# Row-tiled, interleaved gate and centring matmuls around the look-ahead transpose in the late loop of the compact path

A Trainium2 kernel in Tile, reviewed for correctness before it was run.

## The reference

~~~python
import numpy as np
import jax
import jax.numpy as jnp
def _softmax(x, axis=-1):
    return jax.nn.softmax(x, axis=axis)
def _gelu(x):
    return jax.nn.gelu(x, approximate=True)
def _silu(x):
    return jax.nn.silu(x)
def _sigmoid(x):
    return jax.nn.sigmoid(x)
def _layernorm(x, axis=-1, eps=1e-5):
    m = jnp.mean(x, axis=axis, keepdims=True)
    v = jnp.var(x, axis=axis, keepdims=True)
    return (x - m) / jnp.sqrt(v + eps)
def _scatter_add(tgt, idx, src, axis=0):
    return tgt.at[idx].add(src)
def _segment_sum(src, seg, n):
    return jax.ops.segment_sum(src, seg, n)
kernel_name = 'mk_conv_preact_d2_conv_nhwc64_2f6f09'
def setup_inputs(seed: int = 0):
    np.random.seed(seed)
    _w = jnp.asarray
    def _rec_inputs():
        import jax
        import jax.numpy as jnp
        _gk = jax.random.key(seed)
        x = -0.0003929 + 0.9999 * jax.random.normal(jax.random.fold_in(_gk, 1), (1, 512, 512, 64), jnp.float32)
        return x
    x = _rec_inputs()
    def _L0_conv_setup():
        import jax, jax.numpy as jnp
        import numpy as np
        B, L, D, H = (1, 512, 64, 64)
        EPS = 1e-05
        def _ln(x, w, b):
            mu = jnp.mean(x, axis=-1, keepdims=True)
            var = jnp.var(x, axis=-1, keepdims=True)
            return (x - mu) * jax.lax.rsqrt(var + EPS) * w + b
        key = jax.random.key(seed)
        ks = jax.random.split(key, 16)
        s = 0.02
        return {'x': jax.random.normal(ks[0], (B, L, L, D), dtype=jnp.float32), 'sequence_mask': jax.random.randint(ks[1], (B, L), 0, 2, dtype=jnp.int32), 'norm_w': jnp.ones((D,), jnp.float32), 'norm_b': jnp.zeros((D,), jnp.float32), 'left_w': jax.random.normal(ks[2], (D, H), jnp.float32) * s, 'left_b': jnp.zeros((H,), jnp.float32), 'right_w': jax.random.normal(ks[3], (D, H), jnp.float32) * s, 'right_b': jnp.zeros((H,), jnp.float32), 'lgate_w': jax.random.normal(ks[4], (D, H), jnp.float32) * s, 'lgate_b': jnp.ones((H,), jnp.float32), 'rgate_w': jax.random.normal(ks[5], (D, H), jnp.float32) * s, 'rgate_b': jnp.ones((H,), jnp.float32), 'ogate_w': jax.random.normal(ks[6], (D, D), jnp.float32) * s, 'ogate_b': jnp.ones((D,), jnp.float32), 'onorm_w': jnp.ones((H,), jnp.float32), 'onorm_b': jnp.zeros((H,), jnp.float32), 'out_w': jax.random.normal(ks[7], (H, D), jnp.float32) * s, 'out_b': jnp.zeros((D,), jnp.float32)}
    _L0_conv_all = _L0_conv_setup()
    _L0_conv_in = {k: v for k, v in _L0_conv_all.items() if k in ('sequence_mask', 'norm_w', 'norm_b', 'left_w', 'left_b', 'right_w', 'right_b', 'lgate_w', 'lgate_b', 'rgate_w', 'rgate_b', 'ogate_w', 'ogate_b', 'onorm_w', 'onorm_b', 'out_w', 'out_b', )}
    del _L0_conv_all
    def _L1_conv_setup():
        import jax, jax.numpy as jnp
        import numpy as np
        MODES = 12
        IN_C = 64
        OUT_C = 64
        key = jax.random.key(seed)
        k1, k2, k3 = jax.random.split(key, 3)
        x = jax.random.normal(k1, (8, 256, 256, IN_C), dtype=jnp.float32)
        w_real = jax.random.normal(k2, (IN_C, OUT_C, MODES, MODES), dtype=jnp.float32) * 0.01
        w_imag = jax.random.normal(k3, (IN_C, OUT_C, MODES, MODES), dtype=jnp.float32) * 0.01
        return {'x': x, 'w_real': w_real, 'w_imag': w_imag}
    _L1_conv_all = _L1_conv_setup()
    _L1_conv_in = {k: v for k, v in _L1_conv_all.items() if k in ('w_real', 'w_imag', )}
    del _L1_conv_all
    return {
        "x": x,
        "L0_conv_sequence_mask": _L0_conv_in["sequence_mask"],
        "L0_conv_norm_w": _L0_conv_in["norm_w"],
        "L0_conv_norm_b": _L0_conv_in["norm_b"],
        "L0_conv_left_w": _L0_conv_in["left_w"],
        "L0_conv_left_b": _L0_conv_in["left_b"],
        "L0_conv_right_w": _L0_conv_in["right_w"],
        "L0_conv_right_b": _L0_conv_in["right_b"],
        "L0_conv_lgate_w": _L0_conv_in["lgate_w"],
        "L0_conv_lgate_b": _L0_conv_in["lgate_b"],
        "L0_conv_rgate_w": _L0_conv_in["rgate_w"],
        "L0_conv_rgate_b": _L0_conv_in["rgate_b"],
        "L0_conv_ogate_w": _L0_conv_in["ogate_w"],
        "L0_conv_ogate_b": _L0_conv_in["ogate_b"],
        "L0_conv_onorm_w": _L0_conv_in["onorm_w"],
        "L0_conv_onorm_b": _L0_conv_in["onorm_b"],
        "L0_conv_out_w": _L0_conv_in["out_w"],
        "L0_conv_out_b": _L0_conv_in["out_b"],
        "L1_conv_w_real": _L1_conv_in["w_real"],
        "L1_conv_w_imag": _L1_conv_in["w_imag"],
    }
def reference(x, L0_conv_sequence_mask, L0_conv_norm_w, L0_conv_norm_b, L0_conv_left_w, L0_conv_left_b, L0_conv_right_w, L0_conv_right_b, L0_conv_lgate_w, L0_conv_lgate_b, L0_conv_rgate_w, L0_conv_rgate_b, L0_conv_ogate_w, L0_conv_ogate_b, L0_conv_onorm_w, L0_conv_onorm_b, L0_conv_out_w, L0_conv_out_b, L1_conv_w_real, L1_conv_w_imag):
    import jax
    import jax.numpy as jnp
    def _L0_conv_ref(x, sequence_mask, norm_w, norm_b, left_w, left_b, right_w, right_b, lgate_w, lgate_b, rgate_w, rgate_b, ogate_w, ogate_b, onorm_w, onorm_b, out_w, out_b):
        import jax, jax.numpy as jnp
        import numpy as np
        B, L, D, H = (1, 512, 64, 64)
        EPS = 1e-05
        def _ln(x, w, b):
            mu = jnp.mean(x, axis=-1, keepdims=True)
            var = jnp.var(x, axis=-1, keepdims=True)
            return (x - mu) * jax.lax.rsqrt(var + EPS) * w + b
        xn = _ln(x, norm_w, norm_b)
        left = xn @ left_w + left_b
        right = xn @ right_w + right_b
        m = sequence_mask.astype(xn.dtype)
        mask = (m[:, :, None] * m[:, None, :])[..., None]
        left = left * mask
        right = right * mask
        left = left * jax.nn.sigmoid(xn @ lgate_w + lgate_b)
        right = right * jax.nn.sigmoid(xn @ rgate_w + rgate_b)
        out_gate = jax.nn.sigmoid(xn @ ogate_w + ogate_b)
        out = jnp.einsum('bkjd,bkid->bijd', left, right)
        out = _ln(out, onorm_w, onorm_b)
        out = out @ out_w + out_b
        return out * out_gate
    def _L1_conv_ref(x, w_real, w_imag):
        import jax, jax.numpy as jnp
        import numpy as np
        MODES = 12
        IN_C = 64
        OUT_C = 64
        xc = jnp.transpose(x, (0, 3, 1, 2)).astype(jnp.complex64)
        x_ft = jnp.fft.fft2(xc, axes=(-2, -1))
        x_ft = x_ft[:, :, :MODES, :MODES]
        w = w_real + 1j * w_imag
        out_ft = jnp.einsum('bcmn,comn->bomn', x_ft, w)
        B = x.shape[0]
        H, W = (x.shape[1], x.shape[2])
        out_full = jnp.zeros((B, OUT_C, H, W), dtype=jnp.complex64)
        out_full = out_full.at[:, :, :MODES, :MODES].set(out_ft)
        out = jnp.fft.ifft2(out_full, axes=(-2, -1))
        return jnp.transpose(jnp.real(out), (0, 2, 3, 1))
    def _gn(v, G=32, eps=1e-5):
        B_, H_, W_, C_ = v.shape
        g = v.reshape(B_, H_, W_, G, C_ // G)
        m = jnp.mean(g, axis=(1, 2, 4), keepdims=True)
        s = jnp.var(g, axis=(1, 2, 4), keepdims=True)
        return ((g - m) / jnp.sqrt(s + eps)).reshape(v.shape)
    def _ln_c(v, eps=1e-6):
        m = jnp.mean(v, axis=-1, keepdims=True)
        s = jnp.var(v, axis=-1, keepdims=True)
        return (v - m) / jnp.sqrt(s + eps)
    def _ln_t(v, eps=1e-5):
        m = jnp.mean(v, axis=-1, keepdims=True)
        s = jnp.var(v, axis=-1, keepdims=True)
        return (v - m) / jnp.sqrt(s + eps)
    def _to_tokens(v):
        B_, H_, W_, C_ = v.shape
        return v.reshape(B_, H_ * W_, C_)
    def _from_tokens(t, like):
        return t.reshape(like.shape)
    x = x + _L0_conv_ref(_gn(x), L0_conv_sequence_mask, L0_conv_norm_w, L0_conv_norm_b, L0_conv_left_w, L0_conv_left_b, L0_conv_right_w, L0_conv_right_b, L0_conv_lgate_w, L0_conv_lgate_b, L0_conv_rgate_w, L0_conv_rgate_b, L0_conv_ogate_w, L0_conv_ogate_b, L0_conv_onorm_w, L0_conv_onorm_b, L0_conv_out_w, L0_conv_out_b)
    x = x + _L1_conv_ref(_gn(x), L1_conv_w_real, L1_conv_w_imag)
    return x
_drawn_inputs = setup_inputs
def setup_inputs(seed=0):
    import zlib
    import numpy as np
    out = dict(_drawn_inputs(seed))
    spreads = {'L0_conv_norm_w': (1.0, 0.6),
     'L0_conv_norm_b': (0.0, 0.603),
     'L0_conv_left_b': (0.0, 0.537),
     'L0_conv_right_b': (0.0, 0.731),
     'L0_conv_lgate_b': (1.0, 0.6),
     'L0_conv_rgate_b': (1.0, 0.6),
     'L0_conv_ogate_b': (1.0, 0.6),
     'L0_conv_onorm_w': (1.0, 0.6),
     'L0_conv_onorm_b': (0.0, 0.686),
     'L0_conv_out_b': (0.0, 0.1)}
    factors = {'L0_conv_left_w': 4.187,
     'L0_conv_right_w': 3.934,
     'L0_conv_lgate_w': 23.353,
     'L0_conv_rgate_w': 31.853,
     'L0_conv_ogate_w': 8.0,
     'L1_conv_w_real': 8.0,
     'L1_conv_w_imag': 42.002}
    for name, (base, spread) in spreads.items():
        noise = np.random.default_rng([zlib.crc32(name.encode()), seed]).standard_normal(out[name].shape)
        drawn = base * np.exp(spread * noise) if base else spread * noise
        out[name] = jnp.asarray(drawn.astype(out[name].dtype))
    for name, factor in factors.items():
        out[name] = (out[name] * factor).astype(out[name].dtype)
    return out
~~~

## The kernel before

This version passed the check below.

Parts that the change does not touch are left out, as marked.

~~~python
from contextlib import ExitStack
import numpy as np
import concourse.bass as bass
import concourse.tile as tile
from concourse import mybir
from concourse._compat import with_exitstack
F32 = mybir.dt.float32
I32 = mybir.dt.int32
AF = mybir.ActivationFunctionType
ALU = mybir.AluOpType
AX = mybir.AxisListType
PSUM = bass.MemoryType.PSUM
DRAM = bass.MemoryType.DRAM
P = 128
N = 512
C = 64
S = 4
HALF = N // 2
RB = 8
NB = N // RB
U = RB // 2
G = 32
MODES = 12
M2 = 2 * MODES
EPS = 1e-5
JC = 32
NJ = N // JC
K = 2 * P
AHEAD = 15
SHARE = 22
QB = 4
@with_exitstack
def conv_preact_kernel(ctx: ExitStack, tc: tile.TileContext, t: dict):
    nc = tc.nc
    x, out = t["x"], t["out"]
    const = ctx.enter_context(tc.tile_pool(name="const", bufs=1))
    dram = ctx.enter_context(tc.tile_pool(name="dram", bufs=1, space=DRAM))
    x1_d = dram.tile([N, N, C], F32, name="x1_d")
    x1_h = [dram.tile([N, HALF, C], F32, name=f"x1_h{h}") for h in range(2)]
    fwd_d = dram.tile([M2, N, C], F32, name="fwd_d")
    inv_d = dram.tile([M2, N, C], F32, name="inv_d")
    mask_i32 = const.tile([P, 4], I32, name="mask_i32")
    nc.sync.dma_start(mask_i32, t["sequence_mask"].rearrange("o (b p) -> p (o b)", p=P))
    def load_const(name, shape):
        c = const.tile(shape, F32, name=name)
        nc.scalar.dma_start(c, t[name])
        return c
    rank_p = const.tile([P, 4], F32, name="rank_p")
    slot_t = const.tile([P, 4, 2 + M2], F32, name="slot_t")
    slot_row = const.tile([1, N], I32, name="slot_row")
    src_i = const.tile([P, 4, NJ], I32, name="src_i")
    few_i = const.tile([P, NJ // 2], F32, name="few_i")
    n_i = const.tile([1, 1], I32, name="n_i")
    with tc.tile_pool(name="ix", bufs=1) as xp, tc.tile_pool(
        name="ixp", bufs=1, space=PSUM
    ) as xps, tc.manual_schedule():
        def load_here(queue, name, shape):
            c = xp.tile(shape, F32, name=name)
# ... lines 59 to 72 left out
        valid = xp.tile([P, 4], F32, name="valid")
        nc.vector.tensor_scalar(valid, table[:, :, 1], 0.0, None, ALU.not_equal)
        cum_ps = xps.tile([P, 8], F32, name="cum_ps")
        nc.tensor.matmul(cum_ps[:, 0:4], tri, valid, start=True, stop=True)
        nc.tensor.matmul(cum_ps[:, 4:8], ones, valid, start=True, stop=True)
        cum = xp.tile([P, 8], F32, name="cum")
# ... lines 79 to 83 left out
        rest = xp.tile([P, 4], F32, name="rest")
        nc.vector.scalar_tensor_tensor(rest, table[:, :, 0], cum[:, 7:8], cum[:, 0:4], ALU.add, ALU.subtract)
        d = xp.tile([P, 4], F32, name="rank_d")
# ... lines 87 to 89 left out
        hot = xp.tile([P, 4, N], F32, name="hot")
# ... lines 91 to 95 left out
        for sb in range(4):
            slot_ps = xps.tile([P, 2 + M2], F32, name="slot_ps", bufs=2)
# ... lines 98 to 104 left out
            base = xp.tile([P, 1], F32, name="base", bufs=2)
            nc.vector.tensor_scalar(base, slot_t[:, sb, 0:1], float(NJ), None, ALU.mult)
            nc.vector.tensor_scalar(src_i[:, sb, :], iota[:, :NJ], base, None, ALU.add)
        row_ps = xps.tile([1, N], F32, name="row_ps")
# ... lines 109 to 114 left out
    def load_weights(pool, queue):
        def per_channel(name):
            v = pool.tile([P, 1], F32, name="v_" + name)
# ... lines 118 to 127 left out
        ):
            raw = pool.tile([P, P], F32, name="raw_" + name)
            b = pool.tile([P, 1], F32, name="v_" + name)
# ... lines 131 to 138 left out
        def steps(keep, room):
            made = {}
            def begin(name, nw, nb, raw, b, k):
                scaled = pool.tile([P, P], F32, name="scaled_" + name, tag="scaled")
# ... lines 143 to 146 left out
            def end(name, nw, nb, raw, b, k):
                ps = made.pop(name)
                weights[name] = keep.tile([P, P], F32, name="w_" + name)
                biases[name] = keep.tile([P, 1], F32, name="b_" + name)
# ... lines 151 to 153 left out
        return loaded, steps
    def rsqrt(pool, total, scale, eps, shape, y=None):
        out, steps = rsqrt_steps(pool, total, scale, eps, shape, y)
        for step in steps:
            step()
        return out
    def rsqrt_steps(pool, total, scale, eps, shape, y=None):
        v, w, h, out = (pool.tile(shape, F32, name="rq_" + k) for k in ("v", "w", "h", "out"))
        if y is None:
            y = pool.tile(shape, F32, name="rq_y")
# ... lines 164 to 175 left out
    def chunk_sets(pool, count, groups=G):
        return [pool.tile([P, groups, count], F32, name=f"set_{k}") for k in ("mean", "var")]
# ... lines 178 to 185 left out
    def join_chunks(pool, sets, i, stats):
# ... lines 187 to 192 left out
        between = pool.tile([P, stats.shape[1]], F32, name="between")
        nc.vector.tensor_reduce(between, means, AX.X, ALU.add)
        nc.vector.scalar_tensor_tensor(var, var, 1.0 / count, between, ALU.mult, ALU.add)
    def group_norm_affine(keep, sets, each, name, with_mean=lambda: None, with_variance=lambda ab: None, rooms=None):
        groups, n = sets[0].shape[1:]
        avg = avg_p if groups == G else avg_c
        ab = keep.tile([P, 3], F32, name="ab_" + name)
        with tc.tile_pool(name="gn_" + name, bufs=1) as gp, ExitStack() as own:
            if rooms is None:
                gps = own.enter_context(tc.tile_pool(name="gnp_" + name, bufs=1, space=PSUM))
                rooms = [lambda k=k: gps.tile([P, groups], F32, name=k + "_ps") for k in ("mean", "var")]
            part = gp.tile([P, groups], F32, name="part")
# ... lines 205 to 208 left out
            mean = gp.tile([P, groups], F32, name="mean")
            nc.vector.tensor_scalar(mean, mean_ps, 1.0 / (n * each), None, ALU.mult)
            d = gp.tile([P, groups, n], F32, name="gn_d")
# ... lines 212 to 216 left out
            v = gp.tile([P, groups], F32, name="v")
# ... lines 218 to 220 left out
            if groups == G:
                mine = gp.tile([P, 2, G], F32, name="mine")
# ... lines 223 to 235 left out
    def spectral(ab2, mode):
        with tc.tile_pool(name="sw", bufs=1) as sw, tc.tile_pool(name="sps", bufs=1, space=PSUM) as sps, tc.tile_pool(
            name="spq", bufs=2, space=PSUM
        ) as spq:
            hbasis = sw.tile([P, 4, 3, MODES], F32, name="c_hbasis")
            nc.scalar.dma_start(hbasis, t["c_hbasis"])
            hinv = sw.tile([MODES, 3, N], F32, name="c_hinv")
            nc.scalar.dma_start(hinv, t["c_hinv"])
            ft = sw.tile([P, 4, M2, C], F32, name="fwd_l")
            for hb in range(4):
                nc.sync.dma_start(ft[:, hb], fwd_d[:, hb * P : (hb + 1) * P, :].rearrange("n p c -> p n c"))
            wc = sw.tile([P, 2, C, MODES * MODES], F32, name="wc")
# ... lines 248 to 250 left out
            xf_ps = sps.tile([P, MODES, MODES], F32, name="xf_ps")
# ... lines 252 to 262 left out
            xf = sw.tile([P, MODES, MODES], F32, name="xf")
# ... lines 264 to 267 left out
            of_ps = sps.tile([P, MODES, MODES], F32, name="of_ps")
# ... lines 269 to 276 left out
            of = sw.tile([P, MODES, P], F32, name="of")
            nc.vector.memset(of, 0.0)
            nc.vector.tensor_copy(of[:, :, :MODES], of_ps)
            oft = sw.tile([MODES, MODES, 2, C], F32, name="oft")
            for n4 in range(3):
                ops = spq.tile([P, 4, P], F32, name="oft_ps")
# ... lines 283 to 285 left out
            qt = sw.tile([P, 4, M2, C], F32, name="qt")
            for hb in range(4):
                hs = slice(hb * P, (hb + 1) * P)
                for part in range(2):
                    for nh in range(2):
                        ns = slice(6 * nh, 6 * nh + 6)
                        ps = spq.tile([P, 6, C], F32, name="q_ps")
# ... lines 293 to 299 left out
    def general(gc):
        lr_d = dram.tile([2, 2, C, N, HALF], F32, name="lr_d")
        gate_d = dram.tile([2, C, N, HALF], F32, name="gate_d")
        tri_d = dram.tile([2, C, N, HALF], F32, name="tri_d")
        def load_here(name, shape):
            c = gc.tile(shape, F32, name=name)
            nc.scalar.dma_start(c, t[name])
            return c
        with tc.tile_pool(name="wprep", bufs=1) as wp, tc.tile_pool(name="wps", bufs=2, space=PSUM) as wps:
            for step in load_weights(wp, nc.scalar)[1](gc, lambda: wps.tile([P, P + 1], F32, name="made_ps")):
# ... lines 310 to 312 left out
        mask_j = gc.tile([P, N], F32, name="mask_j")
        mask_i = gc.tile([P, S], F32, name="mask_i")
        mask_k2 = gc.tile([P, 4], F32, name="mask_k2")
        with tc.tile_pool(name="mprep", bufs=1) as mp:
            mask = t["sequence_mask"]
            mj = mp.tile([P, N], I32, name="mj")
            nc.scalar.dma_start(mj, mask.broadcast_to([P, N]))
            mi = mp.tile([P, S], I32, name="mi")
            nc.scalar.dma_start(mi, mask.rearrange("b (p s) -> p (b s)", s=S))
            mk = mp.tile([P, 4], I32, name="mk")
# ... lines 323 to 330 left out
            mkf = mp.tile([P, 4], F32, name="mkf")
            nc.vector.tensor_copy(mkf, mk)
            nc.vector.tensor_mul(mask_k2, mkf, mkf)
        TOK = 128
        NCH = N * N // (P * TOK)
        with tc.tile_pool(name="st1", bufs=1) as sp:
            stats = sp.tile([P, G, NCH, 6], F32, name="stats1")
            with tc.tile_pool(name="st1x", bufs=3) as xp:
                xs = x.rearrange("b h w c -> (b h w) c").rearrange("(n p k) c -> n p (k c)", p=P, k=TOK)
                for n in range(NCH):
                    xt = xp.tile([P, TOK * C], F32, name="xs_t")
# ... lines 342 to 354 left out
        def layer_norm_sums(ps_pool, sq_pool, var, u, src):
            cps = ps_pool.tile([P, N], F32, name="center_ps", tag="a")
            nc.tensor.matmul(cps, center, src, start=True, stop=True)
            sq = sq_pool.tile([P, N], F32, name="sq")
# ... lines 359 to 361 left out
        def layer_norm_rstd(pool, var):
            ve = pool.tile([P, U * 4 * 2], F32, name="ln_ve")
            nc.vector.tensor_scalar_add(ve, var.rearrange("p u b a -> p (u b a)"), EPS)
            sd = pool.tile([P, U * 4 * 2], F32, name="ln_sd")
            nc.scalar.activation(sd, ve, AF.Sqrt)
            rs = pool.tile([P, U * 4 * 2], F32, name="ln_rs")
            nc.vector.reciprocal(rs, sd)
            rb = pool.tile([P, U * 4 * 2, C], F32, name="ln_rb")
# ... lines 370 to 374 left out
        def layer_norm_scale(ps_pool, dst, src, rb):
            rps = ps_pool.tile([P, N], F32, name="rstd_ps", tag="a")
            transposed(rps, rb)
            nc.vector.tensor_mul(dst, src, rps)
        with tc.tile_pool(name="bx", bufs=3) as xp, tc.tile_pool(name="bg", bufs=3) as gp, tc.tile_pool(
            name="bw", bufs=3
        ) as wk, tc.tile_pool(name="bo", bufs=2) as op, tc.tile_pool(name="bpa", bufs=3, space=PSUM) as pa, tc.tile_pool(
            name="bpv", bufs=1, space=PSUM
        ) as pv, tc.tile_pool(name="bpp", bufs=4, space=PSUM) as pp:
            def proj_in(q):
                xt = xp.tile([P, U * N], F32, name="bx_t")
                nc.sync.dma_start(xt.rearrange("p (h f) -> p h f", h=RB), rows(x[0], q))
                gt = gp.tile([P, U * N], F32, name="g_t")
                var = pv.tile([P, U, 4, 2], F32, name="var_ps")
                for u in range(U):
                    tps = pa.tile([P, N], F32, name="xt_ps", tag="a")
# ... lines 391 to 394 left out
            def proj_out(q, gt, rb):
                og = op.tile([P, U * N], F32, name="o_ogate")
                res = [op.tile([P, U * N], F32, name=f"o_sides{a}") for a in range(2)]
                for u in range(U):
                    xn = wk.tile([P, N], F32, name="xn")
                    layer_norm_scale(pa, xn, unit(gt, u), unit(rb, u))
                    def project(k):
                        pair = []
                        for a in range(2):
                            h = slice(a * C, (a + 1) * C)
                            ps = pp.tile([P, N], F32, name=k + "_ps", tag="p")
# ... lines 406 to 409 left out
                    for gps in project("gates"):
                        sig = wk.tile([P, N], F32, name="sig")
# ... lines 412 to 415 left out
                    ops = pp.tile([P, N], F32, name="ogate_ps", tag="p")
# ... lines 417 to 429 left out
        with tc.tile_pool(name="cin", bufs=3) as ip, tc.tile_pool(name="cout", bufs=3) as op, tc.tile_pool(
            name="cps", bufs=6, space=PSUM
        ) as pp:
            for c in range(C):
                lt = ip.tile([P, 4, 2, HALF], F32, name="lt")
                rt = ip.tile([P, 4, 2, HALF], F32, name="rt")
# ... lines 436 to 438 left out
                rm = ip.tile([P, 4, N], F32, name="rm")
                for kb in range(4):
                    nc.scalar.mul(rm[:, kb, :], rt[:, kb].rearrange("p a f -> p (a f)"), mask_k2[:, kb : kb + 1])
                ot = op.tile([P, S, N], F32, name="tri_o")
                for ab in range(4):
                    s = 2 * (ab % 2) + ab // 2
                    ps = pp.tile([P, N], F32, name="tri_ps")
# ... lines 446 to 457 left out
        with tc.tile_pool(name="st2", bufs=1) as sp:
            stats = sp.tile([P, G, NB, 6], F32, name="stats2")
            with tc.tile_pool(name="dx", bufs=3) as xp, tc.tile_pool(name="dt", bufs=3) as tp, tc.tile_pool(
                name="dg", bufs=2
            ) as gp, tc.tile_pool(name="dw", bufs=3) as wk, tc.tile_pool(
                name="dpa", bufs=3, space=PSUM
            ) as pa, tc.tile_pool(name="dpv", bufs=1, space=PSUM) as pv, tc.tile_pool(
                name="dpp", bufs=3, space=PSUM
            ) as pp, tc.tile_pool(name="dpf", bufs=1, space=PSUM) as pf:
                def out_in(q):
                    tt = tp.tile([P, U * N], F32, name="tri_t")
                    nc.sync.dma_start(tt, batch(tri_d, q))
                    gt = gp.tile([P, U * N], F32, name="gate_t")
                    nc.sync.dma_start(gt, batch(gate_d, q))
                    xt = xp.tile([P, U * N], F32, name="dx_t")
                    nc.sync.dma_start(xt.rearrange("p (h f) -> p h f", h=RB), rows(x[0], q))
                    var = pv.tile([P, U, 4, 2], F32, name="ovar_ps")
# ... lines 475 to 477 left out
                def out_out(q, tt, gt, xt, rb):
                    for u in range(U):
                        on = wk.tile([P, N], F32, name="on")
                        layer_norm_scale(pa, on, unit(tt, u), unit(rb, u))
                        ops = pp.tile([P, N], F32, name="out_ps", tag="p")
                        nc.tensor.matmul(ops, weights["out"], on, start=True, stop=True)
                        z = wk.tile([P, N], F32, name="z")
                        nc.vector.scalar_tensor_tensor(z, ops, biases["out"], unit(gt, u), ALU.add, ALU.mult)
                        zps = pp.tile([P, N], F32, name="z_ps", tag="p")
# ... lines 487 to 493 left out
                    fps = pf.tile([M2, RB * C], F32, name="fwd_ps")
                    for s in range(S):
                        nc.tensor.matmul(fps, wbasis[:, s, :], xs[:, :, s, :], start=(s == 0), stop=(s == S - 1))
                    ft = wk.tile([M2, RB * C], F32, name="fwd_t")
# ... lines 498 to 510 left out
        with tc.tile_pool(name="ex", bufs=4) as xp, tc.tile_pool(name="ei", bufs=4) as ip, tc.tile_pool(
            name="eps", bufs=6, space=PSUM
        ) as pp:
            for q in range(NB):
                xt = xp.tile([P, RB, S, C], F32, name="ex_t")
                flat = xt.rearrange("p h s c -> p h (s c)")
                nc.sync.dma_start(flat, rows(x1_d, q))
                it = ip.tile([M2, RB * C], F32, name="inv_t")
                nc.sync.dma_start(it, inv_d[:, q * RB : (q + 1) * RB, :].rearrange("n h o -> n (h o)"))
                for s in range(S):
                    ps = pp.tile([P, RB, C], F32, name="inv_ps")
# ... lines 522 to 524 left out
    def compact(fc):
        left_d = dram.tile([C, K, K], F32, name="left_d")
        right_d = dram.tile([C, K, K], F32, name="right_d")
        u_d = dram.tile([P, K + 1, 2, C], F32, name="u_d")
        modes_d = dram.tile([N, M2, C], F32, name="modes_d")
        tri_d = dram.tile([C, K, K], F32, name="tri_d")
        tiles = x.rearrange("o h (k j) c -> (o h k) (j c)", k=NJ)
        mask_k2 = fc.tile([P, 4], F32, name="mask_k2c")
        nc.vector.tensor_mul(mask_k2, slot_t[:, :, 1], slot_t[:, :, 1])
        hb = fc.tile([P, 4, 32], F32, name="hb")
# ... lines 535 to 538 left out
        def gather(dst, src, idx, r, jc):
            nc.gpsimd.indirect_dma_start(
                out=dst, out_offset=None, in_=src, in_offset=bass.IndirectOffsetOnAxis(ap=idx[:, r, jc : jc + 1], axis=0)
            )
        def slots_of(engine, jc, first=0, last=JC):
            regs = []
            for k in range(first, last, 16):
# ... lines 546 to 552 left out
        xc = held.enter_context(tc.tile_pool(name="xc", bufs=1)).tile([P, K + 1, 2, C], F32, name="xc")
# ... lines 554 to 556 left out
        EARLY = 3
# ... lines 558 to 562 left out
        mask_s = fc.tile([P, K], F32, name="mask_s")
        mask_own = fc.tile([P, 2], F32, name="mask_own")
        dst_i = fc.tile([P, 4, NJ // 2], I32, name="dst_i")
        base = fc.tile([P, 4], F32, name="dst_base")
        center_x = fc.tile([P, P], F32, name="center_x")
        gate_x = fc.tile([P, P], F32, name="gate_x")
        with tc.tile_pool(name="wt", bufs=1) as cp:
            with tc.tile_pool(name="f1", bufs=1) as sp, tc.tile_pool(name="f1x", bufs=2) as xp, tc.tile_pool(
                name="f1y", bufs=4
            ) as yp, tc.tile_pool(name="f1p", bufs=6, space=PSUM) as pt, tc.manual_schedule():
                loaded, _ = load_weights(cp, nc.sync)
                mkp = ExitStack()
                mk = mkp.enter_context(tc.tile_pool(name="mk", bufs=1, space=PSUM))
                made = mk.tile([P, 4, P], F32, name="made_w")
                made_b = mk.tile([P, 4], F32, name="made_b")
                b_all = fc.tile([P, 4], F32, name="b_all")
                scales = {}
                def scale_weights(i):
                    name, nw, nb, raw, b, k = loaded[i]
                    scales[i] = cp.tile([P, P], F32, name="scaled_" + name, tag="scaled")
# ... lines 583 to 588 left out
                def keep_weights():
                    for i, (name, nw, nb, raw, b, k) in enumerate(loaded):
                        weights[name] = raw if i < 2 else fc.tile([P, P], F32, name="w_" + name)
# ... lines 592 to 594 left out
                def widen(i):
                    column = biases[("ogate", "out")[i]] if i < 2 else slot_t[:, i - 2, 1:2]
                    scales[i] = cp.tile([P, P], F32, name=f"wide{i}", tag="scaled")
# ... lines 598 to 600 left out
                def keep_wide():
                    for i, name in enumerate(("ogate", "out")):
                        rows_of[name] = fc.tile([P, C], F32, name="bias_row_" + name)
# ... lines 604 to 609 left out
                def fetch_tile(jc):
                    xg = xp.tile([P, 2, JC, C], F32, name="xg")
                    xgs[jc] = xg, [xg[:, 0], xg[:, 1]] + [yp.tile([P, JC, C], F32, name="yg") for _ in range(2)]
                    for r, part in enumerate(xgs[jc][1]):
                        gather(part.rearrange("p j c -> p (j c)"), tiles, src_i, r, jc)
                def keep(engine, copy, jc, first, last):
                    for j, slot in enumerate(slots_of(engine, jc, first, last), first):
                        copy(xc[:, bass.ds(slot, 1)].rearrange("p o r c -> p (o r) c"), xgs[jc][0][:, :, j, :])
                fetch_tile(0)
                fetch_tile(1)
                for jc in range(NJ):
                    if jc % quarter == 0:
                        stats = sp.tile([P, 1, 16 * quarter, 6], F32, name="stats1c")
# ... lines 623 to 630 left out
                    for r in range(4):
                        flat = xgs[jc][1][r].rearrange("p j c -> p (j c)")
                        for c in range(4):
                            ps = pt.tile([P, 4, P], F32, name="x_ps")
# ... lines 635 to 653 left out
            def load_sides(c, rows=slice(0, P)):
                for k, (name, src) in enumerate((("left", left_d), ("right", right_d))):
                    if (name, c) not in raws:
# ... lines 657 to 659 left out
                        else:
                            raws[name, c] = ip.tile([P, 2, K], F32, name=name + "_raw")
                    nc.sync.dma_start(raws[name, c][rows], src[c].rearrange("(p b) k -> p b k", b=2)[rows])
            rs_d = dram.tile([K // 4 // QB, 2, QB, 4 * P], F32, name="rs_d")
            with tc.tile_pool(name="fn", bufs=3) as np_, tc.tile_pool(name="fw", bufs=2) as wk, tc.tile_pool(
                name="fr", bufs=3
            ) as rp, tc.tile_pool(name="fg", bufs=1) as sp, tc.tile_pool(name="fo", bufs=5) as op, tc.tile_pool(
                name="fpt", bufs=2, space=PSUM
            ) as pt, tc.tile_pool(name="fpp", bufs=1, space=PSUM) as pp, tc.tile_pool(
                name="fpc", bufs=1, space=PSUM
            ) as pc, tc.manual_schedule():
# ... lines 671 to 676 left out
                def turn_x(q):
                    if q < 2 or q > 5:
                        tps = pt.tile([P, 4, P], F32, name="xc_ps")
                    else:
                        tps = pp.tile([P, N], F32, name=four[q - 2]).rearrange("p (i k) -> p i k", i=4)
# ... lines 682 to 684 left out
                def spare(name):
                    return pc.tile([P, N], F32, name=name)
# ... lines 687 to 693 left out
                def centered(q):
                    if q % 2 == 0 or q >= lead:
                        cps = spare("cc_ps")
                    else:
                        cps = spare("rc_ps") if q < 7 else pp.tile([P, N], F32, name=four[(q - 7) // 2])
# ... lines 699 to 703 left out
                    sq = wk.tile([P, 8, C], F32, name="sqc")
                    nc.scalar.activation(sq, cps, AF.Square)
                    k, n = divmod(q, QB)
                    if n == 0:
                        totals[k] = rp.tile([P, QB * 8], F32, name="total")
# ... lines 709 to 712 left out
                def spread(k):
                    ps = spare("rc_ps")[: QB * 8, :P]
                    nc.tensor.transpose(ps, rss.pop(k), ident)
                    turned = np_.tile([QB * 8, P], F32, name="turned_c")
                    nc.scalar.copy(turned, ps)
                    nc.gpsimd.dma_start(rs_d[k].rearrange("r n (i p) -> (r n i) p", p=P), turned)
                    rbs[k] = np_.tile([P, QB, N], F32, name="rbc")
# ... lines 720 to 726 left out
                def normed(q):
                    k, n = divmod(q, QB)
                    xns[q] = wk.tile([P, N], F32, name="xnc")
                    nc.vector.tensor_mul(xns[q], gts(q), rbs[k][:, n])
                def project(q, k):
                    made = [pp.tile([P, N], F32, name=f"{k}_c{r}") for r in range(2)]
# ... lines 733 to 741 left out
                def own_of(b):
                    own = sp.tile([P, P], F32, name=f"own{b}", tag="wide")
# ... lines 744 to 756 left out
                for q in range(-lead - 1, groups):
                    live = lambda i: 0 <= q + i < groups
                    if live(0):
                        gates = project(q, "gates")
                        sigs = [sp.tile([P, N], F32, name=f"sigc{r}") for r in range(2)]
# ... lines 762 to 782 left out
                    if live(0):
                        sides = project(q, "sides")
                        xns.pop(q)
                        res = op.tile([P, 4, 2, P], F32, name="o_c")
# ... lines 787 to 805 left out
        with held:
            with tc.tile_pool(name="ti", bufs=5) as ip, tc.tile_pool(name="tt", bufs=3) as tp, tc.tile_pool(
                name="to", bufs=4
            ) as op, tc.tile_pool(name="tpt", bufs=5, space=PSUM) as ps_t, tc.tile_pool(
                name="tpo", bufs=3, space=PSUM
            ) as ps_o, tc.manual_schedule():
                turned_c, sides_c = {}, {}
                def turn_sides(c):
                    for name in ("left", "right"):
                        raw = raws.pop((name, c))
                        tps = turned_c[name, c] = ps_t.tile([P, 2, K], F32, name="side_ps")
# ... lines 817 to 821 left out
                def keep_sides(c):
                    lt = tp.tile([P, 2, K], F32, name="left_t")
                    nc.vector.tensor_copy(lt, turned_c.pop(("left", c)))
                    rt = tp.tile([P, 2, K], F32, name="right_t")
# ... lines 826 to 832 left out
                def product(c):
                    lt, rt = sides_c.pop(c)
                    ps = ps_o.tile([P, 2, K], F32, name="tri_c_ps")
# ... lines 836 to 840 left out
                    out_t = op.tile([P, 2, K], F32, name="tri_t")
# ... lines 842 to 857 left out
            SIZE = 8
            LEAD = 13
            RING = 5
            first = K * 2 // 64
            total_g = (first + len(units)) * SIZE
            with tc.manual_schedule(), tc.tile_pool(name="late", bufs=1) as lp:
                sets = chunk_sets(lp, 8)
                col_basis = lp.tile([P, 4, M2], F32, name="col_basis")
                nc.scalar.dma_start(col_basis, t["c_table"][:, :, 2:])
                turn = lp.tile([P, P], F32, name="turn")
                nc.scalar.dma_start(turn, t["c_turn"])
                last_basis = lp.tile([P, 8, M2], F32, name="last_basis")
                nc.scalar.dma_start(last_basis, t["c_last_basis"])
                last_mask = lp.tile([P, M2], F32, name="last_mask")
                nc.scalar.dma_start(last_mask, t["c_last_mask"])
                sums = lp.tile([P, MODES, M2], F32, name="sums")
# ... lines 874 to 879 left out
                def columns(h, pool):
                    q = P if h < 3 else P - JC
                    by = modes_t.rearrange("p (m k) c -> p m (k c)", k=2)
                    ps = pool.tile([P, 4, P], F32, name="t_ps").rearrange("p i k -> p (i k)")[:, : MODES * M2]
# ... lines 884 to 909 left out
                ps_t = transposed.enter_context(tc.tile_pool(name="np_t", bufs=2, space=PSUM))
                with tc.tile_pool(name="np_x", bufs=LEAD + 2) as tp, tc.tile_pool(name="np_q", bufs=2) as sqp, tc.tile_pool(
                    name="np_s", bufs=3
                ) as small, tc.tile_pool(name="oz", bufs=4) as zp, tc.tile_pool(
                    name="o1", bufs=1
                ) as s1, tc.tile_pool(name="np_n", bufs=1, space=PSUM) as ps_n, tc.tile_pool(name="opf", bufs=1, space=PSUM) as ps_f, ExitStack() as products:
                    ps_y = products.enter_context(tc.tile_pool(name="np_b", bufs=2, space=PSUM))
                    ps_c = ps_w = None
                    both = lp.tile([P, P], F32, name="both")
                    for h in range(2):
                        hs = slice(h * C, (h + 1) * C)
                        nc.vector.tensor_copy(both[hs, :C], center[hs, hs])
                        nc.vector.tensor_copy(both[hs, C:], weights["out"][hs, hs])
                    scratch = ps_n.tile([P, 4, P], F32, name="scratch")
                    sum_ps = [scratch[:, 3, i * G : (i + 1) * G] for i in range(2)]
                    bias_ps = {"out": scratch[:, 2, :C], "ogate": scratch[:, 2, C:]}
                    for name, ps in bias_ps.items():
                        nc.vector.tensor_copy(ps, rows_of[name])
                    totals = [scratch[:, i, : SIZE * 8] for i in range(2)]
                    factors = [scratch[:, i, SIZE * 8 :] for i in range(2)]
                    eps = lp.tile([P, 1], F32, name="eps")
                    nc.vector.memset(eps, EPS)
                    xts, rss, sqs, us, zs, fs, st = {}, {}, {}, {}, {}, {}, {}
                    last = len(units) - 1
                    products_t = [place(6).rearrange("p n c -> p (n c)")[:, i * 2 * N : (i + 1) * 2 * N] for i in range(4)]
# ... lines 935 to 942 left out
                    def transpose(s):
                        k, n = divmod(s, SIZE)
                        if k < first:
                            return
                        flat = x_of(k - first).rearrange("p n c -> p (n c)")
                        tps = ps_t.tile([P, 4, P], F32, name="t_ps")
                        for i in range(4):
                            o = (8 * n + 2 * i) * C
                            nc.tensor.transpose(tps[:, i, :], flat[:, o : o + P], ident)
                        xts[s] = tp.tile([P, 4, P], F32, name="xt_c")
                        nc.scalar.activation(xts[s], tps, AF.Identity, bias=ab1[:, 2:3])
                    def times(pool, name, s, w):
                        ps = pool.tile([P, 8, C], F32, name=name)
                        for i in range(4):
                            nc.tensor.matmul(ps[:, 2 * i : 2 * i + 2, :], xts[s][:, i, :], w, start=True, stop=True)
                        return ps
                    def centered(s):
                        if s >= first * SIZE:
                            return times(ps_c, "c_ps", s, center_x)
                        ps = ps_y.tile([P, 2, 4, P], F32, name="y_ps")
                        q, e = divmod(s, 2)
                        of = products_t[q % 4][:, e * N : (e + 1) * N].rearrange("p (i k) -> p i k", i=4)
                        for i in range(4):
                            for h in range(2):
                                hs = slice(h * C, (h + 1) * C)
                                nc.tensor.matmul(ps[:, h, i, :], of[hs, i, :], both[hs], start=True, stop=True)
                        xts[s] = tp.tile([P, 4, P], F32, name="xt_c")
                        return ps
                    def raw(s):
                        return xts[s].rearrange("p h (i c) -> p (h i) c", c=C).rearrange("p (h i) c -> p h i c", h=2)
                    def of_pair(t, e):
                        return t.rearrange("p (h e i) c -> p h e i c", h=2, e=2)[:, :, e]
                    def squared(s, cps):
                        n = s % SIZE
                        if n % 2 == 0:
                            sqs[s // 2] = sqp.tile([P, 16, C], F32, name="sq_c")
                        sq = sqs[s // 2][:, 8 * (n % 2) : 8 * (n % 2) + 8, :]
                        if s >= first * SIZE:
                            nc.scalar.activation(sq, cps, AF.Square)
                        else:
                            nc.scalar.activation(of_pair(sqs[s // 2], n % 2), cps[:, :, :, :C], AF.Square)
                            nc.scalar.copy(raw(s), cps[:, :, :, C:])
                    def summed(s):
                        k, n = divmod(s, SIZE)
                        nc.vector.tensor_reduce(
                            totals[k % 2][:, 8 * (n - 1) : 8 * (n + 1)], sqs.pop(s // 2), AX.X, ALU.add
                        )
                    def root(k):
                        rss[k] = small.tile([P, SIZE * 8], F32, name="rs_n")
# ... lines 992 to 997 left out
                    def load_u(jc):
                        us[jc] = place(5 + jc % 2).rearrange("p (j r) c -> p j r c", r=2)
                        for j, slot in enumerate(slots_of(mybir.EngineType.SP, jc)):
                            nc.sync.dma_start(us[jc][:, j], u_d[:, bass.ds(slot, 1)].rearrange("p o r c -> p (o r) c"))
                    def gated(k, c):
# ... lines 1003 to 1011 left out
                    def finished():
                        z = zs.pop((last, 3))
                        made = [ps_c.tile([P, 8, C], F32, name="c_ps") for _ in range(2)]
# ... lines 1015 to 1027 left out
                    def transform(k, r):
                        jc, half = units[k]
                        if k % 2 == 0 and r == 0:
                            fs[jc] = ps_f.tile([P, N], F32, name="f_ps")
                        for g in range(4):
                            o = r * JC + 8 * g
                            nc.tensor.matmul(
                                fs[jc][32 * g : 32 * g + 32, :], hb[:, 2 * half + r, :],
                                x_of(k)[:, o : o + 8, :].rearrange("p j c -> p (j c)"),
                                start=(k % 2 == 0 and r == 0), stop=(k % 2 == 1 and r == 1), tile_position=(0, 32 * g),
                            )
                    def save(jc):
# ... lines 1040 to 1055 left out
                    def statistics(k, groups):
                        if k % 4 == 0 and 0 in groups:
                            st[k // 4] = s1.tile([P, G, 4, 6], F32, name="stats2c", bufs=2)
# ... lines 1059 to 1069 left out
                    def join_rest(i):
                        means, _, _, count = chunks(sets, st[i])
                        between = s1.tile([P, G], F32, name="between")
# ... lines 1073 to 1077 left out
                    for s in range(-LEAD, total_g + 2 * SIZE):
                        k, n = divmod(s, SIZE)
                        v = k - first
                        def held(i):
                            return 0 <= v - i < len(units)
                        while loaded < K // 8 and 2 * loaded - LEAD - 5 <= s:
                            load_product(loaded)
                            loaded += 1
                        if s + LEAD < total_g:
                            transpose(s + LEAD)
                        wps = cps = None
                        if s + LEAD - 1 == first * SIZE:
                            products.close()
                            ps_c = products.enter_context(tc.tile_pool(name="np_c", bufs=2, space=PSUM))
                            ps_w = products.enter_context(tc.tile_pool(name="np_w", bufs=2, space=PSUM))
                        if 0 <= s < total_g:
                            wps = raw(s) if k < first else times(ps_w, "w_ps", s, gate_x)
                            del xts[s]
                        if 0 <= s + LEAD - 1 < total_g:
                            cps = centered(s + LEAD - 1)
                        if n in (0, 4) and held(1):
                            transform(v - 1, n // 4)
                        if n % 2 == 0:
                            i, c = (0, n // 2 - 1) if n >= 2 else (1, 3)
                            if held(i):
                                nc.scalar.activation(zs[v - i, c], zs[v - i, c], AF.Sigmoid)
                        if n == 5 and 0 <= k + 1 < first + len(units):
                            root(k + 1)
                        if cps is not None:
                            squared(s + LEAD - 1, cps)
                        if n == 5 and held(1) and v % 2 == 0:
                            save(units[v - 1][0])
                        if n == 3 and held(2) and v % 4 == 1:
                            join_squares(v // 4 - 1)
                        if n % 2 == 1:
                            i, c = (0, (n - 3) // 2) if n >= 3 else (1, 3)
                            if held(i) and (v - i, c) != (last, 3):
                                gated(v - i, c)
                            elif held(i):
                                finished()
                        else:
                            i, c = (0, (n - 4) // 2) if n >= 4 else (1, 2 + n // 2)
                            if held(i) and (v - i, c) != (last, 3):
                                added(v - i, c)
                        if EARLY <= v + 3 < len(units):
# ... lines 1123 to 1126 left out
                        if (v, n) in ((last - 2, 3), (last - 1, 3), (last, 3)):
                            fetch_rows(len(fetched))
                        if v == last and 2 <= n < 6:
                            prepare(range(6 * n - 12, 6 * n - 6))
                        if n >= 3 and held(1):
                            statistics(v - 1, range(4 * (n - 3), 4 * (n - 2)))
                        if n < 3 and held(2):
                            statistics(v - 2, range(4 * (n + 5), 4 * (n + 6)))
                        if held(2) and v % 4 == 1:
                            if n == 2:
                                join_means(v // 4 - 1)
                            if n == 4:
                                join_rest(v // 4 - 1)
                        if 0 <= s + LEAD - 2 < total_g and (s + LEAD - 2) % 2 == 1:
                            summed(s + LEAD - 2)
                        if n == 7 and k + 1 in rss:
                            nc.vector.reciprocal(factors[(k + 1) % 2] if k + 1 < first else rss[k + 1], rss[k + 1])
                        if wps is not None:
                            c, odd = divmod(n, 2)
                            if not odd:
                                z = zp.tile([P, 16, C], F32, name="z_t")
# ... lines 1148 to 1193 left out
                with tc.tile_pool(name="lq", bufs=1) as qp, tc.tile_pool(name="lx0", bufs=1) as xp0, tc.tile_pool(
                    name="lx1", bufs=1
                ) as xp1, tc.tile_pool(name="lx2", bufs=1) as xp2:
                    xps = (xp0, xp1, xp2)
                    picks = qp.tile([P, MODES, 3 * 36], F32, name="picks")
                    for i, xp in enumerate(xps):
                        buffers += [xp.tile([P, JC, C], F32, name=f"lx_t{i}_{j}") for j in range((2, 2, 1)[i])]
# ... lines 1201 to 1208 left out
                    pick4 = qp.tile([P, 4], F32, name="pick4")
                    nc.scalar.dma_start(pick4, t["c_pick4"])
                    rinv = qp.tile([P, 4, P], F32, name="rinv")
                    nc.scalar.dma_start(rinv, t["c_rinv"])
                    col_inv = qp.tile([P, 2, 4, P], F32, name="col_inv")
                    nc.scalar.dma_start(col_inv, t["c_col_inv"])
                    with tc.tile_pool(name="sps", bufs=1, space=PSUM) as sps:
                        turned = sps.tile([P, MODES, M2], F32, name="turned")
# ... lines 1217 to 1222 left out
                        v = qp.tile([P, 2, MODES, MODES], F32, name="v_modes")
# ... lines 1224 to 1236 left out
                        mixed_ps = sps.tile([P, 3, C, 4], F32, name="mixed_ps")
# ... lines 1238 to 1251 left out
                        mixed = qp.tile([P, 3, C], F32, name="mixed")
                        nc.vector.tensor_reduce(mixed.rearrange("p m c -> p (m c)"), own, AX.X, ALU.add)
                    transposed.close()
                    qs = [qp.tile([P, C // 2, 32], F32, name=f"q_sb{i}") for i in range(2)]
                    for q in qs:
                        nc.gpsimd.memset(q[:, :, M2:], 0.0)
                    def back_columns(jb, pq, pt, first):
                        it = parts[:, jb // 2, : 256 * 16].rearrange("p (j o) -> p j o", o=16)
                        for g2 in range(2):
                            pair = [pq.tile([P, 4, 2, C], F32, name="q_ps")[:, :3] for _ in range(2)]
# ... lines 1262 to 1279 left out
                        for o4 in range(4):
                            ps = pt.tile([P, 4, P], F32, name="it_ps")
# ... lines 1282 to 1289 left out
                    with tc.tile_pool(name="lpq0", bufs=4, space=PSUM) as pq, tc.tile_pool(
# ... lines 1291 to 1293 left out
                    with tc.tile_pool(name="lpq", bufs=2, space=PSUM) as pq, tc.tile_pool(
                        name="lpt", bufs=2, space=PSUM
                    ) as pt, tc.tile_pool(name="lps", bufs=4, space=PSUM) as pp:
                        for jc in range(NJ):
                            for b in range(4):
# ... lines 1299 to 1301 left out
                                for g in range(4):
                                    ps = pp.tile([P, JC, 16], F32, name="l_ps")
# ... lines 1304 to 1322 left out
    with tc.If(rows_with_mask < K + 1) as few:
        with tc.tile_pool(name="fconst", bufs=1) as fc:
            compact(fc)
    with few.Else():
        with tc.tile_pool(name="gconst", bufs=1) as gc:
            general(gc)
def _constants():
# ... lines 1330 to 1351 left out
    last_mask = np.tile(np.arange(32)[:, None] == np.arange(M2).reshape(MODES, 2).T.reshape(-1), (4, 1))
    made = {
# ... lines 1354 to 1358 left out
        "c_iota": np.tile(np.arange(N), (P, 1)),
# ... lines 1360 to 1375 left out
def kernel(**inputs):
# ... lines 1377 to 1382 left out
    for name, a in given.items():
        arrays[f"in_{name}"] = a
        t[name] = nc.dram_tensor(f"in_{name}", a.shape, mybir.dt.from_np(a.dtype), kind="ExternalInput").ap()
    t["out"] = nc.dram_tensor("out_x", (1, N, N, C), F32, kind="ExternalOutput").ap()
# ... lines 1387 to 1391 left out
~~~

## The change

In the main loop of the compact path, each step transposes one x group and multiplies two earlier groups by `gate_x` and `center_x`. Both weights are block diagonal, so a 128-row product can be replaced by two 64-row products that skip the zero blocks. The two jobs take opposite row halves, so neighbouring matmuls sit in different halves of the PE array and write different PSUM banks. The step's transpose goes between the two passes, and steps with no transpose keep the full-width form.

~~~diff
--- before.py
+++ after.py
@@ -950,16 +950,15 @@
                             o = (8 * n + 2 * i) * C
                             nc.tensor.transpose(tps[:, i, :], flat[:, o : o + P], ident)
                         xts[s] = tp.tile([P, 4, P], F32, name="xt_c")
                         nc.scalar.activation(xts[s], tps, AF.Identity, bias=ab1[:, 2:3])
-                    def times(pool, name, s, w):
-                        ps = pool.tile([P, 8, C], F32, name=name)
-                        for i in range(4):
+                    def times(ps, s, w, i, h=None):
+                        if h is None:
                             nc.tensor.matmul(ps[:, 2 * i : 2 * i + 2, :], xts[s][:, i, :], w, start=True, stop=True)
-                        return ps
+                        else:
+                            hs = slice(h * C, (h + 1) * C)
+                            nc.tensor.matmul(ps[:, 2 * i + h, :], xts[s][hs, i, :], w[hs, hs], start=True, stop=True)
                     def centered(s):
-                        if s >= first * SIZE:
-                            return times(ps_c, "c_ps", s, center_x)
                         ps = ps_y.tile([P, 2, 4, P], F32, name="y_ps")
                         q, e = divmod(s, 2)
                         of = products_t[q % 4][:, e * N : (e + 1) * N].rearrange("p (i k) -> p i k", i=4)
                         for i in range(4):
@@ -1082,20 +1081,37 @@
                             return 0 <= v - i < len(units)
                         while loaded < K // 8 and 2 * loaded - LEAD - 5 <= s:
                             load_product(loaded)
                             loaded += 1
-                        if s + LEAD < total_g:
-                            transpose(s + LEAD)
                         wps = cps = None
                         if s + LEAD - 1 == first * SIZE:
                             products.close()
                             ps_c = products.enter_context(tc.tile_pool(name="np_c", bufs=2, space=PSUM))
                             ps_w = products.enter_context(tc.tile_pool(name="np_w", bufs=2, space=PSUM))
+                        jobs = []
+                        if first * SIZE <= s < total_g:
+                            wps = ps_w.tile([P, 8, C], F32, name="w_ps")
+                            jobs.append((wps, s, gate_x))
+                        ahead = s + LEAD - 1
+                        if first * SIZE <= ahead < total_g:
+                            cps = ps_c.tile([P, 8, C], F32, name="c_ps")
+                            jobs.append((cps, ahead, center_x))
+                        turning = first * SIZE <= s + LEAD < total_g
+                        for part in range(2):
+                            for i in range(4):
+                                for j, job in enumerate(jobs):
+                                    if turning:
+                                        times(*job, i, (part + j) % 2)
+                                    elif part == 0:
+                                        times(*job, i)
+                            if turning and part == 0:
+                                transpose(s + LEAD)
+                        if 0 <= s < first * SIZE:
+                            wps = raw(s)
                         if 0 <= s < total_g:
-                            wps = raw(s) if k < first else times(ps_w, "w_ps", s, gate_x)
                             del xts[s]
-                        if 0 <= s + LEAD - 1 < total_g:
-                            cps = centered(s + LEAD - 1)
+                        if 0 <= ahead < first * SIZE:
+                            cps = centered(ahead)
                         if n in (0, 4) and held(1):
                             transform(v - 1, n // 4)
                         if n % 2 == 0:
                             i, c = (0, n // 2 - 1) if n >= 2 else (1, 3)
~~~

## The check

The check is the build for the chip, then a run in the instruction-level simulator with its race detector on. The run must end, and the outputs must be finite and agree with the reference within bounds. The ways it can end:

A. it passes
B. a data race: two accesses to the same memory (SBUF, PSUM or DRAM) that nothing orders, a PSUM bank conflict among them
C. a semaphore race: a wait that different increments can meet, or an increment or clear that is not ordered with a wait and can change what the wait sees
D. deadlock or hang: instructions wait on each other for ever, whether the build finds the cycle, the simulator stops, or the run times out
E. NaN or inf turns up in an output or on the way
F. wrong values: finite, but they differ from the reference by more than the check allows
G. a read of memory that was never written or still holds another tile's data, or an access out of bounds
H. the build refuses the kernel: no space, an operand or instruction that the hardware rules do not allow, or a check of the builder such as low-precision accumulation
I. the chip stops the program with an error

## The review, before the run

**Row tiles and PSUM banks (least trusted place).** The Trainium skill's PSUM page says that two TensorE writes from different row tiles into one bank and quadrant collide if they overlap. `w_ps` and `c_ps` are each `[P, 8, C]` fp32, 2 KiB, one bank. `(part + j) % 2` gives these PE sequences:
- Both jobs, part 0: W h0, C h1, repeated for four `i`. Neighbours use different banks.
- Then `transpose(s + LEAD)`: four 128-row operations that occupy every row group.
- Part 1: W h1, C h0. Each bank changes row half only across the transposes.
- Next step: both pools have `bufs=2`, so W h0 and C h1 go to the other banks. A bank returns two steps later, after another transpose and its reader's release.
- One job (s = 52..63): C h0 four times, transpose, C h1 four times. The next step uses the other bank.
- Not turning: `times(*job, i)` runs only at `part == 0`, with full rows, so no halves mix.

The retained product branch already issues 64-row matmuls at partitions 0 and 64, with a bank per half (`ps[:, h, i, :]`). The operand form is therefore one the build has accepted.

**Algebra.** `xts[s][:, i, :]` holds two tokens of 64 channels on its partitions. The old output `2*i : 2*i+2` must not mix tokens, so `w` has to be block diagonal. `ps[:, 2*i+h, :]` from `xts[s][hs, i, :]` and `w[hs, hs]` is K=64, M=128, N=64 and lands on the same token. The dropped products are zeros.

**PSUM bits.** Every matmul is `start=True, stop=True`. Later starts clear bits, not data, and nothing accumulates. The eight starts fill all eight column blocks before a reader runs. The old code already put four starts in one bank.

**Range edges**, with `first*SIZE` = 64:
- s = 51: `turning` is true for 64 and `jobs` is empty. The transpose still runs, then `centered(63)`. Tile creation order (64 before 63) is unchanged.
- s = 52: `products.close()` and the new pools come before `cps` is allocated. `xts[64]` exists from s = 51.
- s = 64: the W job starts. For s < 64, `wps = raw(s)` is taken before `del xts[s]`.
- s = total_g−13: not turning, `ahead` = total_g−1, both jobs full width. From total_g−12 only W remains.
- Before s = 51 the old `transpose` returned at once, so skipping it changes nothing.

**PSUM space.** `ps_t` 2, `ps_n` 1, `ps_f` 1 and `ps_y` 2×2 make 8 banks. After the close, 2+2 replace those four. `finished` still finds tag `c_ps`.

**Deadlock under `manual_schedule`.** Part 0 needs three things:
- the `w_ps` slot from s−2, freed by its consumers;
- the `c_ps` slot from s−2, freed by `squared`;
- `xts[s+12]`, written by ScalarE in step s−1.

None depends on this step's transpose. The transpose needs its `t_ps` slot from an earlier step and x data loaded earlier. ScalarE order is unchanged, since only PE work was moved around its activation.

**`xt_c` slots.** `xts[s..s+13]` is 14 live tiles against `LEAD + 2` = 15. Part 1 still reads `xts[s]` after `xts[s+13]` is created, but that tile can take the slot of `xts[s-2]`, whose reads are finished. There is no forced overlap.

**Readers.** `squared` and the `wps` consumer read the whole tile, so they wait for the last half-matmul. TensorE matmuls complete in program order, so that wait covers the earlier ones.

**Names.** `i` is reassigned before later use. `part`, `j`, `job` and `ahead` have no visible closure reading them. `centered` is now called only below 64, where `ps_y` is open.

The remaining doubt is whether the checker accepts the transposes as the separator between row halves in one bank. They need all row groups, so nothing should overlap.

Chances: A 0.87, B 0.05, C 0.01, D 0.02, E 0.005, F 0.02, G 0.01, H 0.01, I 0.005.

Forecast: A

## The result

The version failed with a data race.

~~~text
PsumBankConflict: PSUM bank conflict (core 0): PE WRITE(c_ps_9247) and the earlier PE WRITE(c_ps_9247) both use PSUM bank 4, partitions 0-31, and nothing orders them: the earlier instruction is PE instruction #3136 and engine PE is only synchronized with PE instructions through #3132. PSUM collision: two Tensor Engine matmuls from different row tiles (stationary operands at SBUF partitions 0 and 64, tiling mode 64x128) write the same PSUM bank quadrant (partitions 0-127 and 0-127) without ordering. The PE array runs different row tiles of one tiling mode concurrently; on trn2 this is NRT error 1004 (PSUM_COLLISION) at 4 or more fp32 columns per matmul and silently wrong sums at 1-2 columns. Order the two with a semaphore wait, or put them on different banks. (neuron-cc's scheduler fences such pairs, in a pass concourse does not run; Tile serializes the accesses to each PSUM bank.)
Prior Instruction I-9251 :  PE Matmult out=[dt.float32@c_ps_9247_set+384:[[512, 128], [1, 64]]] in=[dt.float32@center_x_219_set:[[128, 64], [1, 64]], dt.float32@xt_c_9223_set+384:[[512, 64], [1, 128]]] start_tensor_calc=True stop_tensor_calc=True tile_size=(64, 128) tile_position=(0, 0)  update:S[PE_49]++1
Current Instruction I-9259 :  PE Matmult out=[dt.float32@c_ps_9247_set+64:[[512, 128], [1, 64]]] in=[dt.float32@center_x_219_set+8256:[[128, 64], [1, 64]], dt.float32@xt_c_9223_set+32768:[[512, 64], [1, 128]]] start_tensor_calc=True stop_tensor_calc=True tile_size=(64, 128) tile_position=(64, 0)  update:S[PE_49]++1
~~~

## Why

The fault is that both row halves of a product write one PSUM bank in one step, with no wait that orders one half after the other. The lines are `times(*job, i, (part + j) % 2)` and, inside `times`, `nc.tensor.matmul(ps[:, 2 * i + h, :], xts[s][hs, i, :], w[hs, hs], start=True, stop=True)`. A `[P, 8, C]` fp32 tile is 8 × 64 × 4 = 2048 bytes per partition, exactly one bank. The `h` = 0 blocks (0, 2, 4, 6) and the `h` = 1 blocks (1, 3, 5, 7) interleave in that bank over all four quadrants.

The message decodes onto these lines.
- The prior write is at `c_ps_9247_set+384`. 384 = 6 × 64, so block 6, `i` = 3, `h` = 0, with operands from partition 0.
- The current write is at `+64`, so block 1, `i` = 0, `h` = 1. Its weight offset 8256 is 64 × 128 + 64, the corner `w[hs, hs]`. Its stationary offset 32768 is 64 × 512, so partition 64.
- They are therefore the last matmul of pass 0 and the first of pass 1.

On this tile `h` = 0 comes before `h` = 1. For the `center_x` job that requires `j` = 0, so it is the only job. With `first * SIZE` = 64 and `LEAD` = 13, that means `s` from 52 to 63.

The numbers fit. The four pass-0 matmuls are I-9248 to I-9251. Numbers 9252 to 9258 are seven: the `t_ps` tile, four transposes, the `xt_c` tile and the activation. I-9259 follows. The message does not name the trip within 52 to 63.

Counting one PE instruction per matmul, the four pass-0 matmuls are PE #3133 to #3136. PE has synchronised with itself only through #3132, the instruction just before them. Whatever the transposes and I-9259 waited for, none of it covers #3136. The transposes stand between the two in program order, but the detector does not count that as ordering. It asks for a semaphore wait or different banks.

The operand form is not at fault. `centered` already issues 64-row matmuls from partitions 0 and 64, but into `ps_y.tile([P, 2, 4, P], F32, name="y_ps")`. There `ps[:, h, i, :]` gives each half its own 2 KiB bank. The earlier version of `times` used 128 rows for every write to its bank, so it had no second row tile. Both forms passed.

The turning steps with two jobs have the same shape: W takes `h` = 0 then 1 and C takes 1 then 0, each in one bank. The run stopped before it could show whether they fail too.

No repair is shown. The smallest one supported is to issue `times(*job, i)` at `part == 0` whether or not `turning` holds, and to leave the transpose where it is (not run). That restores the full-row products of the passing version, so it removes the conflict itself, but it gives up the row tiling.

A repair that keeps the tiling can separate the halves by bank (not run). One bank could take the four `h` = 0 blocks of both jobs and a second the four `h` = 1 blocks. That is 512 columns each, two banks per step, and the same four banks at `bufs=2`. The readers would need new indexing, and the readers of the two jobs would then share banks, which two engines must not access at the same time. A PE wait on pass 0 before pass 1 would also order the writes, at the cost of a stall (not run).

The range guards, the moved `raw(s)` and `centered(ahead)`, and the pool switch have no part in this failure.

The message says that Tile serialises accesses to each bank, yet no wait here covered #3136. The loop runs under `tc.manual_schedule()`, but nothing shown says whether that is the reason.

## On a chip

It may do harm. The Trainium skill's PSUM page reports that concurrent writes from two row tiles of one tiling mode into one bank and quadrant raise PSUM_COLLISION (1004) at four or more fp32 columns, and these matmuls write 64. Whether the full-array transposes between the halves keep them apart on silicon is settled by nothing shown.

## The review in hindsight

The review put its least trust in the right place and wrote out the failing sequence, "C h0 four times, transpose, C h1 four times", for the right trips, s = 52..63. It then chose A and gave B 0.05.

"Each bank changes row half only across the transposes" is true of the program order. The step that went wrong is the conclusion drawn from it, "They need all row groups, so nothing should overlap." That took intervening PE instructions in program order as ordering between two row tiles. The PSUM page that the review cites leaves that synchronisation to software, and the changed code puts no wait on pass 0 before pass 1.

The review also quoted `ps[:, h, i, :]` with "a bank per half" and drew from it only that the operand form is accepted. That layout was the evidence: the passing code keeps the two halves in different banks, and the new tile does not.

The algebra, the range edges and the bank totals do not bear on the failure, and the run contradicts none of them.

## What to carry to other kernels

When a full-row matmul is split into row tiles, list for each PSUM bank and quadrant which row tiles of one tiling mode write it, and find the semaphore wait or explicit drain between any two that differ. Other PE instructions in between, even ones that use the whole array, did not count as ordering for the detector here. Disjoint columns did not help either, because the conflict is by bank and quadrant. Where a passing row-tiled product exists in the same kernel, compare its bank layout as well as its operands.
